# Recommendation model: embedding row sums, pairwise products and a three-layer head

A Trainium2 kernel in raw Bass, and a series of changes to it. Each change is traced through the code, then its result is given.

The kernel scores 2048 samples with 39 embedding features, in eight steps of 256 samples. Nine large tables are gathered row by row by the GPSIMD engine; the other thirty are streamed through four `piece` slots, reduced to row sums, and looked up with one-hot matmuls built from digit features. Forty turns look up the first four steps before the main loop; the first four steps of that loop look up the remaining four while the dense layers run. The vector engine forms the pair products, and the tensor engine runs the layers, the first two on values split into a high and a low part. Each engine runs its own program, and counting semaphores alone order the shared SBUF buffers and PSUM banks between engines.

## The inputs

The reference program's inputs, by name, type and shape:

~~~text
dense_ctx: float32 [2048, 16]
ids: int32 [2048, 39]
tbl_0: float32 [1000, 64]
tbl_1: float32 [1000, 64]
tbl_2: float32 [12500, 64]
tbl_3: float32 [1250, 64]
tbl_4: float32 [12500, 64]
tbl_5: float32 [125000, 64]
tbl_6: float32 [125000, 64]
tbl_7: float32 [12500, 64]
tbl_8: float32 [12500, 64]
tbl_9: float32 [1000, 64]
tbl_10: float32 [125000, 64]
tbl_11: float32 [1250, 64]
tbl_12: float32 [1250, 64]
tbl_13: float32 [1000, 64]
tbl_14: float32 [1250, 64]
tbl_15: float32 [1250, 64]
tbl_16: float32 [1000, 64]
tbl_17: float32 [1000, 64]
tbl_18: float32 [1250, 64]
tbl_19: float32 [1000, 64]
tbl_20: float32 [1250, 64]
tbl_21: float32 [12500, 64]
tbl_22: float32 [12500, 64]
tbl_23: float32 [1000, 64]
tbl_24: float32 [1000, 64]
tbl_25: float32 [1250, 64]
tbl_26: float32 [1000, 64]
tbl_27: float32 [1250, 64]
tbl_28: float32 [1000, 64]
tbl_29: float32 [12500, 64]
tbl_30: float32 [1250, 64]
tbl_31: float32 [1250, 64]
tbl_32: float32 [1000, 64]
tbl_33: float32 [1000, 64]
tbl_34: float32 [1250, 64]
tbl_35: float32 [1000, 64]
tbl_36: float32 [1000, 64]
tbl_37: float32 [1250, 64]
tbl_38: float32 [1250, 64]
W_top1: float32 [757, 512]
b_top1: float32 [512]
W_top2: float32 [512, 256]
b_top2: float32 [256]
W_top3: float32 [256, 1]
~~~

## The kernel

This version passes the check below.

~~~python
import numpy as np
import concourse.bass as bass
from concourse import mybir
from contextlib import ExitStack
P = 128
B = 2048
T = B // P
VOCAB = [1000, 1000, 12500, 1250, 12500, 125000, 125000, 12500, 12500, 1000, 125000, 1250, 1250,
         1000, 1250, 1250, 1000, 1000, 1250, 1000, 1250, 12500, 12500, 1000, 1000, 1250, 1000, 1250,
         1000, 12500, 1250, 1250, 1000, 1000, 1250, 1000, 1000, 1250, 1250]
NF = len(VOCAB)
D = 64
ND = NF // 2
NPAIR = NF * ND
NDENSE = 16
K1 = 6
COLS = K1 * P
N1 = 512
N2 = 256
M1 = N1 // P
M2 = N2 // P
TT = 2
NB = TT * P
STEPS = T // TT
N_BIG = 1
AHEAD = 4
ROWS_PER_PIECE = 32
PIECE_SLOTS = 4
ON_SCALAR = (8,)
ROW_TURNS = (14, 15)
BIG_TURNS = (16, 24, 30, 32)
ON_TENSOR = (3, 5, 7)
BIG_AFTER = {4: (0,), 6: (1,), 8: (2, 3)}
A_RING = 2
HOT_RING = 4
SEL_RING = 3
SMALL_LOW = 32
BIG_LOW = P
BIG_COLS = -(-12500 // BIG_LOW)
def plan():
    big = [f for f in range(NF) if VOCAB[f] > 1250]
    big.sort(key=lambda f: VOCAB[f])
    streamed, gathered = big[:N_BIG], big[N_BIG:]
    left = sorted((f for f in range(NF) if VOCAB[f] <= 1250), key=lambda f: -VOCAB[f])
    groups = []
    while left:
        group, used = [], 0
        for f in list(left):
            need = -(-VOCAB[f] // SMALL_LOW)
            if len(group) < P // SMALL_LOW and used + need <= P:
                group.append((f, used))
                used += need
                left.remove(f)
        groups.append(group)
    return gathered, streamed, groups
GATHERED, STREAMED, GROUPS = plan()
NG = len(GATHERED)
NS = len(GROUPS)
NQ = NS + N_BIG
ORDER = GATHERED + [f for group in GROUPS for f, _ in group] + STREAMED
F = NF - NG
KF = 4 * F + 1
SMALL = F - N_BIG
BASE = [sum(len(g) for g in GROUPS[:q]) for q in range(NQ)]
LANES = P // AHEAD
ONE_AT = P - 1
assert N_BIG == 1 and F <= LANES and BASE[NS - 1] + 4 <= LANES
BIG_PIECES = [min(ROWS_PER_PIECE, BIG_COLS - c) for c in range(0, BIG_COLS, ROWS_PER_PIECE)]
CENTRE = (P // 2, BIG_COLS // 2)
def build(nc, ids, dense, tables, small_rows, big_rows, coef, const, w1, w2, b2, w3, out):
    f32 = mybir.dt.float32
    f32r = mybir.dt.float32r
    i32 = mybir.dt.int32
    ALU = mybir.AluOpType
    ACT = mybir.ActivationFunctionType
    AX = mybir.AxisListType
    with ExitStack() as ctx:
        def sb(name, shape, dt=f32):
            return ctx.enter_context(nc.sbuf_tensor(name, shape, dt))
        def bank(name):
            return ctx.enter_context(nc.psum_tensor(name, [P, 2 * NB], f32))
        def sem(name):
            return ctx.enter_context(nc.semaphore(name))
        ids_sb = sb("ids_sb", [P, T, NF], i32)
        index = sb("index", [P, 2, TT, NG], i32)
        rows = sb("rows", [P, 2, TT, NG * D])
        digits = sb("digits", [P, T, 2 * F], i32)
        feat = sb("feat", [P, T, KF])
        featT = sb("featT", [P, T * P], f32r)
        coef_raw = sb("coef_raw", [P, NQ * 2 * P], mybir.dt.int16)
        coef_sb = sb("coef_sb", [P, NQ, 2, P], f32r)
        const_sb = sb("const_sb", [P, const.shape[1]])
        blocks = const_sb[:, 0:4 * NS].rearrange("p (q j) -> p q j", j=4)
        halves = const_sb[:, 4 * NS + 5:4 * NS + 7]
        centre = const_sb[:, 4 * NS + 7:4 * NS + 7 + 2 * F]
        windows = sb("windows", [P, 2, 2 * P + 4])
        windows_r = sb("windows_r", [P, 2, 2 * P + 4], f32r)
        looked_T = sb("looked_T", [P, NB])
        piece = sb("piece", [P, PIECE_SLOTS, ROWS_PER_PIECE * D])
        sums = sb("sums", [P, NS, SMALL_LOW])
        table = sb("table", [P, NQ, P])
        table_hi, table_lo = sb("table_hi", [P, NQ, P], f32r), sb("table_lo", [P, NQ, P], f32r)
        onehot = sb("onehot", [P, HOT_RING, 2, NB], f32r)
        kept = sb("kept", [P, SEL_RING, NB])
        kept_parts = sb("kept_parts", [P, 2, 2, NB], f32r)
        s = sb("s", [P, T, NF + ND])
        z = sb("z", [P, 2, TT, COLS])
        dense_sb = sb("dense_sb", [P, T, NDENSE])
        ident = sb("ident", [P, P])
        w1_raw = sb("w1_raw", [P, K1, N1])
        w2_raw = sb("w2_raw", [P, M1, N2])
        w1_hi, w1_lo = sb("w1_hi", [P, K1, N1], f32r), sb("w1_lo", [P, K1, N1], f32r)
        w2_hi, w2_lo = sb("w2_hi", [P, M1, N2], f32r), sb("w2_lo", [P, M1, N2], f32r)
        b2_sb = sb("b2_sb", [P, M2])
        w3_sb = sb("w3_sb", [P, M2])
        zt_hi, zt_lo = sb("zt_hi", [P, K1 * NB], f32r), sb("zt_lo", [P, K1 * NB], f32r)
        h1_hi, h1_lo = sb("h1_hi", [P, M1 * NB], f32r), sb("h1_lo", [P, M1 * NB], f32r)
        h2 = sb("h2", [P, M2, NB])
        y = sb("y", [P, T])
        zt_ps = [bank("zt_ps0"), bank("zt_ps1")]
        h1_ps = [bank("h1_ps0"), bank("h1_ps1")]
        h2_ps = bank("h2_ps")
        a_ps = bank("a_ps")
        sel_ps = bank("sel_ps")
        s_ps = bank("s_ps")
        a_banks = [a_ps, h2_ps]
        sel_banks = [sel_ps, h1_ps[0], h1_ps[1]]
        looked_ps = s_ps[:, 0:NB]
        first_ps = zt_ps[0][0:LANES, 0:NB]
        back_first = zt_ps[1][:, 0:NB].rearrange("p (t e f) -> p t e f", t=TT, f=LANES)
        back_ps = s_ps[:, NB:2 * NB].rearrange("p (t e f) -> p t e f", t=TT, f=LANES)
        featT_banks = [zt_ps[0], zt_ps[1], zt_ps[1], zt_ps[1]]
        row_ps = zt_ps[1][:, NB:NB + len(ON_TENSOR) * SMALL_LOW]
        ids_in, const_in = sem("ids_in"), sem("const_in")
        coef_in = [sem("coef_in0"), sem("coef_in1")]
        w1_in = [sem("w1_in0"), sem("w1_in1")]
        piece_in = [sem(f"piece_in{n}") for n in range(PIECE_SLOTS)]
        dense_in, w2_in, small_in, y_out = sem("dense_in"), sem("w2_in"), sem("small_in"), sem("y_out")
        gathered = [sem("gathered0"), sem("gathered1")]
        ident_zero, ident_made, pad_made, index_made = (sem("ident_zero"), sem("ident_made"),
                                                        sem("pad_made"), sem("index_made"))
        digits_made, feat_made, featT_done, featT_made = (sem("digits_made"), sem("feat_made"),
                                                          sem("featT_done"), sem("featT_made"))
        coef_made, table_zero, ones_made = sem("coef_made"), sem("table_zero"), sem("ones_made")
        windows_zero, windows_made = sem("windows_zero"), sem("windows_made")
        piece_summed, row_summed, tensor_summed = (sem("piece_summed"), sem("row_summed"),
                                                   sem("tensor_summed"))
        table_made, table_hi_made, table_split = (sem("table_made"), sem("table_hi_made"),
                                                  sem("table_split"))
        a_done, onehot_made, sel_done, kept_made = (sem("a_done"), sem("onehot_made"), sem("sel_done"),
                                                    sem("kept_made"))
        looked_done, looked_copied = sem("looked_done"), sem("looked_copied")
        back_done, looked_made = sem("back_done"), sem("looked_made")
        summed, s_doubled, z_made, dense_copied = (sem("summed"), sem("s_doubled"), sem("z_made"),
                                                   sem("dense_copied"))
        w1_hi_made, w2_hi_made, w1_split, w2_split = (sem("w1_hi_made"), sem("w2_hi_made"),
                                                      sem("w1_split"), sem("w2_split"))
        zt_done, zt_hi_made, zt_lo_made = sem("zt_done"), sem("zt_hi_made"), sem("zt_lo_made")
        h1_done, h1_hi_made, h1_lo_made = sem("h1_done"), sem("h1_hi_made"), sem("h1_lo_made")
        h2_done, h2_made, y_done, y_made = sem("h2_done"), sem("h2_made"), sem("y_done"), sem("y_made")
        pieces = []
        for q in range(NS):
            pieces.append((q, 0, SMALL_LOW))
            for c in BIG_AFTER.get(q, ()):
                pieces.append((NS, ROWS_PER_PIECE * c, BIG_PIECES[c]))
        assert len(pieces) == NS + len(BIG_PIECES)
        def piece_of(q, c=0):
            return [n for n, (of, _, _) in enumerate(pieces) if of == q][c]
        def summed_by_vector(n):
            return sum(2 if q < NS else 1 for q, _, _ in pieces[:n + 1] if q not in ON_SCALAR + ON_TENSOR)
        def summed_by_scalar(n):
            return SMALL_LOW * sum(q in ON_SCALAR for q, _, _ in pieces[:n + 1])
        def summed_by_tensor(n):
            return sum(q in ON_TENSOR for q, _, _ in pieces[:n + 1])
        LAST = NQ - 2
        turns = [(q, e) for q in range(LAST) for e in range(AHEAD)]
        turns += [(q, 0) for q in (LAST, LAST + 1)]
        FIRST_DONE = len(turns) - 1
        turns += [(q, e) for e in range(1, AHEAD) for q in (LAST, LAST + 1)]
        def first_turn(q):
            return [of for of, _ in turns].index(q)
        def share(n, q, total, start, count):
            turn = n - (first_turn(q) - start)
            if not 0 <= turn < count:
                return range(0)
            return range(total * turn // count, total * (turn + 1) // count)
        COEF_FIRST = 2 * 2 * P
        LOOKING = STEPS - AHEAD
        block = ctx.enter_context(nc.Block())
        @block.sync
        def _(sp):
            sp.dma_start(ids_sb[:, :, :], ids.rearrange("(p t) f -> p t f", t=T)).then_inc(ids_in, 16)
            sp.dma_start(const_sb[:, :], const).then_inc(const_in, 16)
            for n, (q, col, count) in enumerate(pieces):
                if n == 0:
                    sp.dma_start(coef_raw[0:KF, 0:COEF_FIRST], coef[:, 0:COEF_FIRST]).then_inc(
                        coef_in[0], 16)
                if n == 1:
                    sp.dma_start(coef_raw[0:KF, COEF_FIRST:], coef[:, COEF_FIRST:]).then_inc(
                        coef_in[1], 16)
                if n >= PIECE_SLOTS:
                    if pieces[n - PIECE_SLOTS][0] in ON_SCALAR:
                        sp.wait_ge(row_summed, summed_by_scalar(n - PIECE_SLOTS))
                    elif pieces[n - PIECE_SLOTS][0] in ON_TENSOR:
                        sp.wait_ge(tensor_summed, summed_by_tensor(n - PIECE_SLOTS))
                    else:
                        sp.wait_ge(piece_summed, summed_by_vector(n - PIECE_SLOTS))
                src = (small_rows[q] if q < NS
                       else big_rows[q - NS][:, col * D:(col + count) * D])
                sp.dma_start(piece[:, n % PIECE_SLOTS, 0:count * D], src).then_inc(
                    piece_in[n % PIECE_SLOTS], 16)
            w1_chunks = w1.rearrange("(k p) n -> p k n", p=P)
            for half in range(2):
                part = slice(half * K1 // 2, (half + 1) * K1 // 2)
                sp.dma_start(w1_raw[:, part, :], w1_chunks[:, part, :]).then_inc(w1_in[half], 16)
            sp.dma_start(dense_sb[:, :, :], dense.rearrange("(p t) d -> p t d", t=T)).then_inc(dense_in, 16)
            sp.dma_start(w2_raw[:, :, :], w2.rearrange("(k p) n -> p k n", p=P)).then_inc(w2_in, 16)
            sp.dma_start(b2_sb[:, :], b2).then_inc(small_in, 16)
            sp.dma_start(w3_sb[:, :], w3).then_inc(small_in, 16)
            sp.wait_ge(y_made, STEPS)
            sp.dma_start(out.rearrange("(p t) o -> p (t o)", t=T), y[:, :]).then_inc(y_out, 16)
            sp.wait_ge(y_out, 16)
        @block.gpsimd
        def _(pool):
            def gather(g, slot):
                nc.gpsimd.tensor_copy(index[:, slot, :, :],
                                      ids_sb[:, bass.ds(g * TT, TT), 0:NG]).then_inc(index_made, 1)
                pool.wait_ge(index_made, g + 1)
                pool.nop(nofuse=True)
                for t in range(TT):
                    for f in range(NG):
                        nc.gpsimd.indirect_dma_start(
                            out=rows[:, slot, t, f * D:(f + 1) * D], out_offset=None, in_=tables[f],
                            in_offset=bass.IndirectOffsetOnAxis(ap=index[:, slot, t, f:f + 1], axis=0),
                        ).then_inc(gathered[slot], 16)
            nc.gpsimd.memset(ident[:, :], 0.0).then_inc(ident_zero, 1)
            pool.wait_ge(ident_zero, 1)
            nc.gpsimd.affine_select(out=ident[:, :], in_=ident[:, :], compare_op=ALU.not_equal, fill=1.0,
                                    base=0, pattern=[[-1, P]], channel_multiplier=1).then_inc(ident_made, 1)
            nc.gpsimd.memset(windows[:, :, :], 0.0).then_inc(windows_zero, 1)
            nc.gpsimd.memset(z[:, :, :, NPAIR + NDENSE:NPAIR + NDENSE + 1], 1.0).then_inc(pad_made, 1)
            nc.gpsimd.memset(z[:, :, :, NPAIR + NDENSE + 1:COLS], 0.0).then_inc(pad_made, 1)
            pool.wait_ge(ids_in, 16)
            gather(0, 0)
            gather(1, 1)
            with pool.Fori(0, (STEPS - 2) // 2) as i:
                for slot in range(2):
                    g = 2 * i + 2 + slot
                    pool.wait_ge(summed, TT * (g - 1))
                    gather(g, slot)
        @block.vector
        def _(dve):
            def make_digits():
                dve.wait_ge(ids_in, 16)
                small, big = ids_sb[:, :, NG:NF - N_BIG], ids_sb[:, :, NF - N_BIG:NF]
                nc.vector.tensor_scalar(digits[:, :, SMALL:F], big, BIG_LOW - 1, None,
                                        ALU.bitwise_and).then_inc(digits_made, 1)
                nc.vector.tensor_scalar(digits[:, :, F + SMALL:2 * F], big, 7, None,
                                        ALU.logical_shift_right).then_inc(digits_made, 1)
                nc.vector.tensor_scalar(digits[:, :, 0:SMALL], small, 5, None,
                                        ALU.logical_shift_right).then_inc(digits_made, 1)
                nc.vector.tensor_scalar(digits[:, :, F:F + SMALL], small, SMALL_LOW - 1, None,
                                        ALU.bitwise_and).then_inc(digits_made, 1)
                dve.wait_ge(const_in, 16)
                dve.wait_ge(digits_made, 4)
            def features_of(half):
                now = slice(half * T // 2, (half + 1) * T // 2)
                nc.vector.tensor_tensor(feat[:, now, 0:2 * F], digits[:, now, :],
                                        centre.unsqueeze(1).broadcast_to((P, T // 2, 2 * F)),
                                        ALU.subtract).then_inc(feat_made, 1)
                dve.wait_ge(feat_made, 2 + 2 * half)
                nc.vector.tensor_tensor(feat[:, now, 2 * F:4 * F], feat[:, now, 0:2 * F],
                                        feat[:, now, 0:2 * F], ALU.mult).then_inc(feat_made, 1)
            def sum_part(q, n, col, count):
                dve.wait_ge(piece_in[n % PIECE_SLOTS], 16 * (n // PIECE_SLOTS + 1))
                at = col if q < NS else 0
                to = sums[:, q, col:col + count] if q < NS else table[:, q, col:col + count]
                nc.vector.tensor_reduce(
                    to, piece[:, n % PIECE_SLOTS, at * D:(at + count) * D].rearrange("p (r d) -> p r d", d=D),
                    axis=AX.X, op=ALU.add).then_inc(piece_summed, 1)
            def sum_half(q, half):
                sum_part(q, piece_of(q), half * SMALL_LOW // 2, SMALL_LOW // 2)
            def sum_big(c):
                sum_part(NS, piece_of(NS, c), ROWS_PER_PIECE * c, BIG_PIECES[c])
            def place(q):
                own = sums[:, q, :]
                if q in ON_SCALAR:
                    dve.wait_ge(row_summed, summed_by_scalar(piece_of(q)))
                elif q in ON_TENSOR:
                    dve.wait_ge(tensor_summed, summed_by_tensor(piece_of(q)))
                    at = ON_TENSOR.index(q) * SMALL_LOW
                    own = row_ps[:, at:at + SMALL_LOW]
                else:
                    dve.wait_ge(piece_summed, summed_by_vector(piece_of(q)))
                nc.vector.tensor_tensor(
                    table[:, q, :].rearrange("p (j c) -> p j c", j=4),
                    own.unsqueeze(1).broadcast_to((P, 4, SMALL_LOW)),
                    blocks[:, q, :].unsqueeze(2).broadcast_to((P, 4, SMALL_LOW)),
                    ALU.mult).then_inc(table_made, 1)
            def table_high(q):
                if q < NS:
                    dve.wait_ge(table_made, q + 1)
                else:
                    dve.wait_ge(table_zero, 1)
                    dve.wait_ge(piece_summed, summed_by_vector(len(pieces) - 1))
                nc.vector.tensor_copy(table_hi[:, q, :], table[:, q, :]).then_inc(table_hi_made, 1)
            def table_low(q):
                dve.wait_ge(table_hi_made, q + 1)
                nc.vector.tensor_tensor(table_lo[:, q, :], table[:, q, :], table_hi[:, q, :].bitcast(f32),
                                        ALU.subtract).then_inc(table_split, 1)
            def keep(n):
                dve.wait_ge(sel_done, n + 1)
                nc.vector.tensor_tensor(kept[:, n % SEL_RING, :], onehot[:, n % HOT_RING, 1, :].bitcast(f32),
                                        sel_banks[n % SEL_RING][:, 0:NB], ALU.mult).then_inc(kept_made, 1)
            def keep_parts(n, slot):
                dve.wait_ge(sel_done, n + 1)
                nc.vector.tensor_tensor(kept_parts[:, slot, :, :],
                                        onehot[:, slot, 1:2, :].bitcast(f32).broadcast_to((P, 2, NB)),
                                        sel_ps[:, :].rearrange("p (h b) -> p h b", h=2),
                                        ALU.mult).then_inc(kept_made, 1)
            def row_sums(g, slot, t, uses):
                dve.wait_ge(gathered[slot], TT * NG * 16 * uses)
                nc.vector.tensor_reduce(s[:, bass.ds(g * TT + t, 1), 0:NG],
                                        rows[:, slot, t, :].rearrange("p (o f d) -> p o f d", o=1, d=D),
                                        axis=AX.X, op=ALU.add).then_inc(summed, 1)
            def double(g, looks):
                dve.wait_ge(summed, TT * (g + 1))
                dve.wait_ge(looked_made, TT * looks)
                nc.vector.tensor_copy(s[:, bass.ds(g * TT, TT), NF:NF + ND],
                                      s[:, bass.ds(g * TT, TT), 0:ND]).then_inc(s_doubled, 1)
                dve.wait_ge(s_doubled, g + 1)
            def pairs(g, slot, t):
                window = bass.AP(s, 1, [[T * (NF + ND), P], [NF + ND, T], [1, ND], [1, NF]])
                now = bass.ds(g * TT + t, 1)
                nc.vector.tensor_tensor(
                    z[:, slot, t:t + 1, 0:NPAIR].rearrange("p t (d i) -> p t d i", d=ND),
                    s[:, now, 0:NF].unsqueeze(2).broadcast_to((P, 1, ND, NF)),
                    window[:, now], ALU.mult).then_inc(z_made, 1)
            def zt_low(g, parity, c):
                dve.wait_ge(zt_hi_made, 3 * g + c + 1)
                part = slice(2 * c * NB, 2 * (c + 1) * NB)
                nc.vector.tensor_tensor(zt_lo[:, part], zt_ps[(3 * parity + c) % 2][:, :],
                                        zt_hi[:, part].bitcast(f32), ALU.subtract).then_inc(zt_lo_made, 1)
            def h1_low(g, c):
                dve.wait_ge(h1_hi_made, 2 * g + c + 1)
                part = slice(2 * c * NB, 2 * (c + 1) * NB)
                nc.vector.scalar_tensor_tensor(out=h1_lo[:, part], in0=h1_ps[c][:, :], scalar=0.0,
                                               in1=h1_hi[:, part].bitcast(f32),
                                               op0=ALU.max, op1=ALU.subtract).then_inc(h1_lo_made, 1)
            def step(g, parity, looking, uses, looks):
                def keeps(first, last):
                    if looking:
                        for q in range(first, last):
                            keep_parts(AHEAD * NQ + g * NQ + q, q % 2)
                more = looking or g + 1 < STEPS
                fetched = looking or g + 2 < STEPS
                nxt = 1 - parity
                keeps(0, 3)
                h1_low(g, 0)
                if more:
                    double(g + 1, looks)
                    pairs(g + 1, nxt, 0)
                keeps(3, 4)
                if more:
                    pairs(g + 1, nxt, 1)
                keeps(4, 5)
                if fetched and looking:
                    row_sums(g + 2, parity, 0, uses)
                keeps(5, 6)
                if fetched and looking:
                    row_sums(g + 2, parity, 1, uses)
                keeps(6, 7)
                h1_low(g, 1)
                if more:
                    zt_low(g + 1, nxt, 0)
                keeps(7, 8)
                if more:
                    zt_low(g + 1, nxt, 1)
                keeps(8, NQ)
                if more:
                    zt_low(g + 1, nxt, 2)
                if fetched and not looking:
                    for t in range(TT):
                        row_sums(g + 2, parity, t, uses)
            def w1_low(half):
                part = slice(half * K1 // 2, (half + 1) * K1 // 2)
                dve.wait_ge(w1_hi_made, half + 1)
                nc.vector.tensor_tensor(w1_lo[:, part, :], w1_raw[:, part, :], w1_hi[:, part, :].bitcast(f32),
                                        ALU.subtract).then_inc(w1_split, 1)
            nc.vector.memset(feat[:, :, 4 * F:KF], 1.0).then_inc(feat_made, 1)
            nc.vector.memset(table[:, NS:NQ, BIG_COLS:P], 0.0).then_inc(table_zero, 1)
            make_digits()
            features_of(0)
            for half in range(2):
                sum_half(0, half)
            place(0)
            table_high(0)
            table_low(0)
            features_of(1)
            dve.wait_ge(windows_zero, 1)
            nc.vector.tensor_copy(windows[:, 0, ONE_AT:ONE_AT + 4],
                                  const_sb[:, 4 * NS:4 * NS + 4]).then_inc(ones_made, 1)
            nc.vector.tensor_copy(windows[:, 1, ONE_AT:ONE_AT + 1],
                                  const_sb[:, 4 * NS + 4:4 * NS + 5]).then_inc(ones_made, 1)
            for n, (q, e) in enumerate(turns[:FIRST_DONE + 1]):
                ahead = q + 1
                if ahead < NS:
                    if e < 2 and ahead not in ON_SCALAR + ON_TENSOR:
                        sum_half(ahead, e)
                    if e == 2:
                        place(ahead)
                    if e == 3:
                        table_high(ahead)
                        table_low(ahead)
                if n in BIG_TURNS:
                    sum_big(BIG_TURNS.index(n))
                if n == BIG_TURNS[-1]:
                    table_high(NS)
                    table_low(NS)
                if n in ROW_TURNS:
                    row_sums(0, 0, ROW_TURNS.index(n), 1)
                keep(n)
            keep(FIRST_DONE + 1)
            keep(FIRST_DONE + 2)
            keep(FIRST_DONE + 3)
            double(0, 1)
            pairs(0, 0, 0)
            keep(FIRST_DONE + 4)
            pairs(0, 0, 1)
            for n in range(FIRST_DONE + 5, len(turns)):
                keep(n)
            w1_low(0)
            zt_low(0, 0, 0)
            w1_low(1)
            zt_low(0, 0, 1)
            zt_low(0, 0, 2)
            dve.wait_ge(w2_hi_made, 1)
            nc.vector.tensor_tensor(w2_lo[:, :, :], w2_raw[:, :, :], w2_hi[:, :, :].bitcast(f32),
                                    ALU.subtract).then_inc(w2_split, 1)
            for t in range(TT):
                row_sums(1, 1, t, 1)
            with dve.Fori(0, LOOKING // 2) as i:
                for j in range(2):
                    step(2 * i + j, j, True, i + 2, 2 * i + j + 2)
            for g in range(LOOKING, STEPS):
                step(g, g % 2, False, g // 2 + 2, min(g, LOOKING) + 2)
        @block.scalar
        def _(act):
            def one_hot(n, bank_, slot):
                act.wait_ge(a_done, n + 1)
                nc.scalar.activation(onehot[:, slot, :, :].rearrange("p a b -> p (a b)"), bank_[:, :],
                                     ACT.Relu).then_inc(onehot_made, 1)
            def copy_looked(source, lanes, count):
                act.wait_ge(looked_done, count)
                nc.scalar.activation(looked_T[0:lanes, :], source, ACT.Copy).then_inc(looked_copied, 1)
            def place_looked(g, source, lane, steps, count):
                act.wait_ge(back_done, count)
                for t in range(TT):
                    nc.scalar.activation(
                        s[:, bass.ds(g * TT, steps * TT), NG:NF].rearrange(
                            "p (e t) f -> p e t f", t=TT)[:, :, t, :],
                        source[:, t, lane:lane + steps, 0:F], ACT.Copy).then_inc(looked_made, 1)
            def w1_high(half):
                part = slice(half * K1 // 2, (half + 1) * K1 // 2)
                act.wait_ge(w1_in[half], 16)
                nc.scalar.activation(w1_hi[:, part, :], w1_raw[:, part, :], ACT.Copy).then_inc(w1_hi_made, 1)
            def coefs(first, last, half):
                act.wait_ge(coef_in[half], 16)
                nc.scalar.activation(coef_sb[0:KF, :, :, :].rearrange("p q a m -> p (q a m)")[:, first:last],
                                     coef_raw[0:KF, first:last], ACT.Copy).then_inc(coef_made, 1)
            def feature_copy(c):
                act.wait_ge(featT_done, c + 1)
                nc.scalar.activation(featT[0:KF, c * 4 * P:(c + 1) * 4 * P], featT_banks[c][0:KF, :],
                                     ACT.Copy).then_inc(featT_made, 1)
            def sum_rows(q, rows_):
                slot = piece_of(q) % PIECE_SLOTS
                act.wait_ge(piece_in[slot], 16 * (piece_of(q) // PIECE_SLOTS + 1))
                for row in rows_:
                    there = piece[:, slot, row * D:(row + 1) * D]
                    nc.scalar.activation(there, there, ACT.Copy,
                                         accum_out=sums[:, q, row:row + 1]).then_inc(row_summed, 1)
            def dense_copy(g, slot):
                nc.scalar.activation(z[:, slot, :, NPAIR:NPAIR + NDENSE], dense_sb[:, bass.ds(g * TT, TT), :],
                                     ACT.Copy).then_inc(dense_copied, 1)
            def zt_high(g, parity, c):
                act.wait_ge(zt_done, 3 * g + c + 1)
                nc.scalar.activation(zt_hi[:, 2 * c * NB:2 * (c + 1) * NB],
                                     zt_ps[(3 * parity + c) % 2][:, :], ACT.Copy).then_inc(zt_hi_made, 1)
            def h1_high(g, c):
                act.wait_ge(h1_done, 2 * g + c + 1)
                nc.scalar.activation(h1_hi[:, 2 * c * NB:2 * (c + 1) * NB], h1_ps[c][:, :],
                                     ACT.Relu).then_inc(h1_hi_made, 1)
            def step(g, parity, looking, more):
                def hots(first, last):
                    if looking:
                        for q in range(first, last):
                            n = AHEAD * NQ + g * NQ + q
                            act.wait_ge(kept_made, n - 1)
                            one_hot(n, a_ps, q % 2)
                hots(0, 3)
                h1_high(g, 0)
                if more:
                    dense_copy(g + 1, 1 - parity)
                hots(3, 7)
                h1_high(g, 1)
                hots(7, 8)
                if more:
                    zt_high(g + 1, 1 - parity, 0)
                    zt_high(g + 1, 1 - parity, 1)
                hots(8, NQ)
                if more:
                    zt_high(g + 1, 1 - parity, 2)
                if looking:
                    copy_looked(looked_ps[0:LANES, :], LANES, g + 3)
                act.wait_ge(h2_done, g + 1)
                for m in range(M2):
                    nc.scalar.activation(h2[:, m, :], h2_ps[:, m * NB:(m + 1) * NB], ACT.Relu,
                                         bias=b2_sb[:, m:m + 1]).then_inc(h2_made, 1)
                if looking:
                    place_looked(g + AHEAD, back_ps, 0, 1, g + 3)
                act.wait_ge(y_done, g + 1)
                nc.scalar.activation(y[:, bass.ds(g * TT, TT)], h2_ps[:, 0:TT], ACT.Copy).then_inc(y_made, 1)
            feature_copy(0)
            coefs(0, COEF_FIRST, 0)
            feature_copy(1)
            for n, (q, e) in enumerate(turns):
                if n == 1:
                    coefs(COEF_FIRST, NQ * 2 * P, 1)
                if n == 2:
                    act.wait_ge(ones_made, 2)
                    nc.scalar.activation(windows_r[:, :, :], windows[:, :, :],
                                         ACT.Copy).then_inc(windows_made, 1)
                if n == FIRST_DONE + 6:
                    place_looked(0, back_first, 0, 1, 1)
                if n >= HOT_RING:
                    act.wait_ge(kept_made, n - HOT_RING + 1)
                one_hot(n, a_banks[n % A_RING], n % HOT_RING)
                if n in (3, first_turn(LAST) - 1):
                    feature_copy(2 if n == 3 else 3)
                if n == FIRST_DONE + 4:
                    copy_looked(first_ps, LANES, 1)
                for summed_group in ON_SCALAR:
                    rows_ = share(n, summed_group, SMALL_LOW, 10, 8)
                    if rows_:
                        sum_rows(summed_group, rows_)
            copy_looked(looked_ps, P, 2)
            w1_high(0)
            act.wait_ge(dense_in, 16)
            dense_copy(0, 0)
            zt_high(0, 0, 0)
            w1_high(1)
            zt_high(0, 0, 1)
            place_looked(1, back_ps, 1, AHEAD - 1, 2)
            act.wait_ge(w2_in, 16)
            nc.scalar.activation(w2_hi[:, :, :], w2_raw[:, :, :], ACT.Copy).then_inc(w2_hi_made, 1)
            zt_high(0, 0, 2)
            act.wait_ge(small_in, 32)
            with act.Fori(0, LOOKING // 2) as i:
                for j in range(2):
                    step(2 * i + j, j, True, True)
            for g in range(LOOKING, STEPS):
                step(g, g % 2, False, g + 1 < STEPS)
        @block.tensor
        def _(pe):
            def select_inputs(q, g, bank_):
                for side in range(2):
                    last = nc.tensor.matmul(bank_[:, side * NB:(side + 1) * NB], coef_sb[0:KF, q, side, :],
                                            featT[0:KF, bass.ds(g * NB, NB)], start=True, stop=True)
                last.then_inc(a_done, 1)
            def select(n, q):
                for half, part in enumerate((table_hi, table_lo)):
                    last = nc.tensor.matmul(sel_banks[n % SEL_RING][:, 0:NB], part[:, q, :],
                                            onehot[:, n % HOT_RING, 0, :], start=(half == 0), stop=(half == 1))
                last.then_inc(sel_done, 1)
            def select_parts(q, slot):
                for half, part in enumerate((table_hi, table_lo)):
                    last = nc.tensor.matmul(sel_ps[:, half * NB:(half + 1) * NB], part[:, q, :],
                                            onehot[:, slot, 0, :], start=True, stop=True)
                last.then_inc(sel_done, 1)
            def window(q, values, lane, lanes):
                first = ONE_AT - BASE[q] - lane
                return values[:, int(q >= NS), first:first + lanes]
            def collect(n, q, e):
                of_first = [n for n, (_, e) in enumerate(turns) if e == 0]
                of_others = [n for n, (_, e) in enumerate(turns) if e > 0]
                numbers, to, lane, lanes = ((of_first, first_ps, 0, LANES) if e == 0 else
                                            (of_others, looked_ps, e * LANES, P))
                last = nc.tensor.matmul(to, window(q, windows, lane, lanes), kept[:, n % SEL_RING, :],
                                        start=(n == numbers[0]), stop=(n == numbers[-1]))
                if n == numbers[-1]:
                    last.then_inc(looked_done, 1)
            def sum_rows(q, chunks):
                slot = piece_of(q) % PIECE_SLOTS
                pe.wait_ge(piece_in[slot], 16 * (piece_of(q) // PIECE_SLOTS + 1))
                at = ON_TENSOR.index(q) * SMALL_LOW
                pe.wait_ge(featT_made, 3)
                if at > 0:
                    pe.wait_ge(table_made, ON_TENSOR[ON_TENSOR.index(q) - 1] + 1)
                for c in chunks:
                    last = nc.tensor.matmul(row_ps[:, at + 2 * c:at + 2 * c + 2],
                                            piece[:, slot, c * P:(c + 1) * P], halves, start=True, stop=True)
                if c == SMALL_LOW // 2 - 1:
                    last.then_inc(tensor_summed, 1)
            def collect_parts(q, slot):
                for half in range(2):
                    last = nc.tensor.matmul(looked_ps[0:LANES, :], window(q, windows_r, 0, LANES),
                                            kept_parts[:, slot, half, :], start=(q == 0 and half == 0),
                                            stop=(q == NQ - 1 and half == 1))
                return last
            def turn_back(target, count):
                pe.wait_ge(looked_copied, count)
                for t in range(TT):
                    last = nc.tensor.transpose(target[:, t, :, :].rearrange("p e f -> p (e f)"),
                                               looked_T[:, t * P:(t + 1) * P], ident[:, :])
                last.then_inc(back_done, 1)
            def turn_first():
                pe.wait_ge(looked_copied, 1)
                for t in range(TT):
                    last = nc.tensor.transpose(zt_ps[1][:, t * P:t * P + LANES],
                                               looked_T[0:LANES, t * P:(t + 1) * P],
                                               ident[0:LANES, 0:LANES])
                last.then_inc(back_done, 1)
            def transpose_z(g, parity, c, first=False):
                if not (first and c < 2):
                    pe.wait_ge(zt_lo_made, 3 * g + c - 1)
                for k in range(2):
                    for t in range(TT):
                        last = nc.tensor.transpose(
                            zt_ps[(3 * parity + c) % 2][:, (k * TT + t) * P:(k * TT + t + 1) * P],
                            z[:, parity, t, (2 * c + k) * P:(2 * c + k + 1) * P], ident[:, :])
                last.then_inc(zt_done, 1)
            def product(out_ap, lhs, rhs, n_chunks, chunks, m):
                terms = [(0, 0), (0, 1), (1, 0)]
                for k in chunks:
                    for a, b in terms:
                        last = nc.tensor.matmul(out_ap, lhs[a][:, k, m * P:(m + 1) * P],
                                                rhs[b][:, k * NB:(k + 1) * NB],
                                                start=(k == 0 and (a, b) == terms[0]),
                                                stop=(k == n_chunks - 1 and (a, b) == terms[-1]))
                return last
            def first_layer(m, half):
                last = product(h1_ps[m // 2][:, (m % 2) * NB:(m % 2 + 1) * NB], (w1_hi, w1_lo),
                               (zt_hi, zt_lo), K1, range(3 * half, 3 * half + 3), m)
                if m % 2 and half:
                    last.then_inc(h1_done, 1)
            def second_layer(m, half):
                last = product(h2_ps[:, m * NB:(m + 1) * NB], (w2_hi, w2_lo), (h1_hi, h1_lo), M1,
                               range(2 * half, 2 * half + 2), m)
                if m == M2 - 1 and half:
                    last.then_inc(h2_done, 1)
            def head(g):
                pe.wait_ge(zt_lo_made, 3 * g + 2)
                first_layer(0, 0)
            def step(g, parity, looking, more):
                def look(q):
                    if not looking:
                        return
                    n = AHEAD * NQ + g * NQ + q
                    pe.wait_ge(onehot_made, n + 1)
                    if q + 1 < NQ:
                        select_inputs(q + 1, g + AHEAD, a_ps)
                    if q > 0:
                        pe.wait_ge(kept_made, n)
                    select_parts(q, q % 2)
                    if q == 1:
                        pe.wait_ge(looked_made, TT * (g + 2))
                    if q > 0:
                        collect_parts(q - 1, (q - 1) % 2)
                if looking:
                    select_inputs(0, g + AHEAD, a_ps)
                pe.wait_ge(zt_lo_made, 3 * (g + 1))
                for n in range(1, 2 * M1):
                    first_layer(n // 2, n % 2)
                    look(n - 1)
                if more:
                    pe.wait_ge(z_made, TT * (g + 2))
                    pe.wait_ge(dense_copied, g + 2)
                    transpose_z(g + 1, 1 - parity, 0)
                    transpose_z(g + 1, 1 - parity, 1)
                look(7)
                pe.wait_ge(h1_lo_made, 2 * g + 1)
                second_layer(0, 0)
                look(8)
                pe.wait_ge(h1_lo_made, 2 * (g + 1))
                second_layer(0, 1)
                look(9)
                if more:
                    transpose_z(g + 1, 1 - parity, 2)
                second_layer(1, 0)
                if looking:
                    pe.wait_ge(kept_made, AHEAD * NQ + (g + 1) * NQ)
                    collect_parts(NQ - 1, (NQ - 1) % 2).then_inc(looked_done, 1)
                second_layer(1, 1)
                if more:
                    head(g + 1)
                if looking:
                    turn_back(back_ps, g + 3)
                pe.wait_ge(h2_made, M2 * (g + 1))
                for t in range(TT):
                    for m in range(M2):
                        last = nc.tensor.matmul(h2_ps[:, t:t + 1], h2[:, m, t * P:(t + 1) * P],
                                                w3_sb[:, m:m + 1], start=(m == 0), stop=(m == M2 - 1))
                last.then_inc(y_done, 1)
            def turn_features(c):
                pe.wait_ge(feat_made, 3 if c < 2 else 5)
                if c == 3:
                    pe.wait_ge(featT_made, 3)
                    pe.wait_ge(table_made, max(ON_TENSOR) + 1)
                for t in range(4):
                    last = nc.tensor.transpose(featT_banks[c][0:KF, t * P:(t + 1) * P],
                                               feat[:, 4 * c + t, :], ident[:, :])
                last.then_inc(featT_done, 1)
            pe.wait_ge(ident_made, 1)
            turn_features(0)
            turn_features(1)
            pe.wait_ge(featT_made, 2)
            pe.wait_ge(coef_made, 1)
            for n in range(A_RING):
                select_inputs(*turns[n], a_banks[n])
            for n, (q, e) in enumerate(turns):
                pe.wait_ge(onehot_made, n + 1)
                later = n + A_RING
                if later < len(turns):
                    if turns[later][0] == 2 and turns[later][1] == 0:
                        pe.wait_ge(coef_made, 2)
                    select_inputs(*turns[later], a_banks[later % A_RING])
                if n == FIRST_DONE + 4:
                    pe.wait_ge(featT_made, 4)
                    turn_first()
                if n >= SEL_RING:
                    pe.wait_ge(kept_made, n - SEL_RING + 1)
                if n == first_turn(q):
                    pe.wait_ge(table_split, q + 1)
                select(n, q)
                if n in (0, first_turn(LAST) - 4):
                    turn_features(2 if n == 0 else 3)
                if n == 2:
                    pe.wait_ge(ones_made, 2)
                    pe.wait_ge(const_in, 16)
                if n >= 2:
                    pe.wait_ge(kept_made, n - 1)
                    collect(n - 2, *turns[n - 2])
                for summed_group in ON_TENSOR:
                    chunks = share(n, summed_group, SMALL_LOW // 2, 8, 6)
                    if chunks:
                        sum_rows(summed_group, chunks)
            for n in range(len(turns) - 2, len(turns)):
                pe.wait_ge(kept_made, n + 1)
                collect(n, *turns[n])
            pe.wait_ge(pad_made, 2)
            pe.wait_ge(z_made, TT)
            pe.wait_ge(dense_copied, 1)
            transpose_z(0, 0, 0, first=True)
            transpose_z(0, 0, 1, first=True)
            turn_back(back_ps, 2)
            transpose_z(0, 0, 2, first=True)
            pe.wait_ge(w1_split, 2)
            head(0)
            pe.wait_ge(windows_made, 1)
            pe.wait_ge(w2_split, 1)
            with pe.Fori(0, LOOKING // 2) as i:
                for j in range(2):
                    step(2 * i + j, j, True, True)
            for g in range(LOOKING, STEPS):
                step(g, g % 2, False, g + 1 < STEPS)
def pair_rows():
    number = {}
    for i in range(NF):
        for j in range(i + 1, NF):
            number[i, j] = len(number)
    found = []
    for d in range(1, ND + 1):
        for i in range(NF):
            a, b = ORDER[i], ORDER[(i + d) % NF]
            found.append(number[min(a, b), max(a, b)])
    return found
def coefficients():
    c = np.zeros((KF, NQ, 2, P), np.int16)
    def put(q, side, at, feature, p):
        c[side * F + feature, q, side, at] = 2 * p
        c[(2 + side) * F + feature, q, side, at] = -1
        c[4 * F, q, side, at] = 1 - p * p
    feature = 0
    for q, group in enumerate(GROUPS):
        for j, (f, base) in enumerate(group):
            for v in range(-(-VOCAB[f] // SMALL_LOW)):
                put(q, 0, base + v, feature, v)
            for v in range(SMALL_LOW):
                put(q, 1, j * SMALL_LOW + v, feature, v)
            feature += 1
    for x in range(N_BIG):
        for v in range(P):
            put(NS + x, 0, v, SMALL + x, v - CENTRE[0])
        for v in range(BIG_COLS):
            put(NS + x, 1, v, SMALL + x, v - CENTRE[1])
    return c.reshape(KF, -1)
def constants():
    blocks = np.zeros((P, NS, 4), np.float32)
    for q, group in enumerate(GROUPS):
        for j, (f, base) in enumerate(group):
            blocks[base:base + -(-VOCAB[f] // SMALL_LOW), q, j] = 1
    ones4 = np.zeros((P, 4), np.float32)
    for j in range(4):
        ones4[j * SMALL_LOW:(j + 1) * SMALL_LOW, j] = 1
    centre = np.zeros((P, 2 * F), np.float32)
    centre[:, SMALL:F] = CENTRE[0]
    centre[:, F + SMALL:] = CENTRE[1]
    one = np.ones((P, 1), np.float32)
    halves = np.zeros((P, 2), np.float32)
    for h in range(2):
        halves[h * D:(h + 1) * D, h] = 1
    return np.concatenate([blocks.reshape(P, -1), ones4, one, halves, centre], axis=1)
def kernel(**inputs):
    import concourse.bacc as bacc
    from concourse.bass_utils import run_bass_kernel_spmd as run
    nc = bacc.Bacc("TRN2", target_bir_lowering=False, num_devices=1)
    arrays = {}
    def put(name, a):
        a = np.ascontiguousarray(a)
        arrays[f"in_{name}"] = a
        return nc.dram_tensor(f"in_{name}", a.shape, mybir.dt.from_np(a.dtype), kind="ExternalInput").ap()
    w1 = np.asarray(inputs["W_top1"])
    laid = np.zeros((COLS, N1), w1.dtype)
    laid[:NPAIR] = w1[pair_rows()]
    laid[NPAIR:NPAIR + NDENSE] = w1[NPAIR:]
    laid[NPAIR + NDENSE] = np.asarray(inputs["b_top1"])
    small = np.zeros((NS, P, SMALL_LOW * D), np.float32)
    for q, group in enumerate(GROUPS):
        for f, base in group:
            flat = np.asarray(inputs[f"tbl_{f}"]).reshape(-1)
            small[q, base:].reshape(-1)[:flat.size] = flat
        if q in ON_TENSOR:
            small[q] = small[q].reshape(P, SMALL_LOW // 2, 2, D).transpose(2, 3, 1, 0).reshape(P, -1)
    big = np.zeros((N_BIG, P, BIG_COLS, D), np.float32)
    for x, f in enumerate(STREAMED):
        padded = np.zeros((BIG_COLS * BIG_LOW, D), np.float32)
        padded[:VOCAB[f]] = np.asarray(inputs[f"tbl_{f}"])
        big[x] = padded.reshape(BIG_COLS, BIG_LOW, D).transpose(1, 0, 2)
    args = [put("ids", np.asarray(inputs["ids"])[:, ORDER]), put("dense_ctx", inputs["dense_ctx"]),
            [put(f"tbl_{f}", inputs[f"tbl_{f}"]) for f in GATHERED],
            put("small", small), put("big", big.reshape(N_BIG, P, BIG_COLS * D)),
            put("coef", coefficients()), put("const", constants()),
            put("w1", laid), put("w2", inputs["W_top2"]),
            put("b2", np.asarray(inputs["b_top2"]).reshape(M2, P).T),
            put("w3", np.asarray(inputs["W_top3"]).reshape(M2, P).T)]
    out = nc.dram_tensor("out_0", (B, 1), mybir.dt.float32, kind="ExternalOutput").ap()
    build(nc, *args, out)
    r = run(nc, [arrays], core_ids=[0])
    return r.results[0]["out_0"]
~~~

## The check

Each version is built for the chip and then run in the instruction-level simulator with its race detector on. The run must end, and the outputs must be finite and agree with the reference within bounds. A version can fail by a data race (a PSUM bank conflict among them), a semaphore race, a deadlock, NaN or inf, wrong values, a read of memory that it has not written, or a refusal by the build. The simulator fills memory that was never written with NaN and refuses most reads of bytes that still belong to an earlier tile.

## Change 1, to the kernel above

~~~diff
--- before.py
+++ after.py
@@ -26,11 +26,11 @@
 AHEAD = 4
 ROWS_PER_PIECE = 32
 PIECE_SLOTS = 4
-ON_SCALAR = (8,)
-ROW_TURNS = (14, 15)
-BIG_TURNS = (16, 24, 30, 32)
-ON_TENSOR = (3, 5, 7)
-BIG_AFTER = {4: (0,), 6: (1,), 8: (2, 3)}
+ON_SCALAR = (5, 8)
+ON_TENSOR = (3, 6)
+STREAM = (0, 1, 2, 3, 5, 4, 6, "big", "big", 8, 7, "big", "big")
+BIG_TURNS = {16: 0, 17: 1, 20: 2, 21: 3, 28: 4, 29: 5, 31: 6}
+ROW_TURNS = {14: (0, 0), 15: (0, 1), 32: (1, 0), 33: (1, 1)}
 A_RING = 2
 HOT_RING = 4
 SEL_RING = 3
@@ -158,16 +158,19 @@
         zt_done, zt_hi_made, zt_lo_made = sem("zt_done"), sem("zt_hi_made"), sem("zt_lo_made")
         h1_done, h1_hi_made, h1_lo_made = sem("h1_done"), sem("h1_hi_made"), sem("h1_lo_made")
         h2_done, h2_made, y_done, y_made = sem("h2_done"), sem("h2_made"), sem("y_done"), sem("y_made")
-        pieces = []
-        for q in range(NS):
-            pieces.append((q, 0, SMALL_LOW))
-            for c in BIG_AFTER.get(q, ()):
-                pieces.append((NS, ROWS_PER_PIECE * c, BIG_PIECES[c]))
-        assert len(pieces) == NS + len(BIG_PIECES)
+        pieces, col = [], 0
+        for q in STREAM:
+            if q == "big":
+                pieces.append((NS, col, min(ROWS_PER_PIECE, BIG_COLS - col)))
+                col += ROWS_PER_PIECE
+            else:
+                pieces.append((q, 0, SMALL_LOW))
+        assert len(pieces) == NS + len(BIG_PIECES) and col >= BIG_COLS
         def piece_of(q, c=0):
             return [n for n, (of, _, _) in enumerate(pieces) if of == q][c]
         def summed_by_vector(n):
-            return sum(2 if q < NS else 1 for q, _, _ in pieces[:n + 1] if q not in ON_SCALAR + ON_TENSOR)
+            return sum((2 if count > ROWS_PER_PIECE // 2 else 1) for q, _, count in pieces[:n + 1]
+                       if q not in ON_SCALAR + ON_TENSOR)
         def summed_by_scalar(n):
             return SMALL_LOW * sum(q in ON_SCALAR for q, _, _ in pieces[:n + 1])
         def summed_by_tensor(n):
@@ -273,15 +276,16 @@
                                         feat[:, now, 0:2 * F], ALU.mult).then_inc(feat_made, 1)
             def sum_part(q, n, col, count):
                 dve.wait_ge(piece_in[n % PIECE_SLOTS], 16 * (n // PIECE_SLOTS + 1))
-                at = col if q < NS else 0
+                at = col - pieces[n][1]
                 to = sums[:, q, col:col + count] if q < NS else table[:, q, col:col + count]
                 nc.vector.tensor_reduce(
                     to, piece[:, n % PIECE_SLOTS, at * D:(at + count) * D].rearrange("p (r d) -> p r d", d=D),
                     axis=AX.X, op=ALU.add).then_inc(piece_summed, 1)
             def sum_half(q, half):
                 sum_part(q, piece_of(q), half * SMALL_LOW // 2, SMALL_LOW // 2)
-            def sum_big(c):
-                sum_part(NS, piece_of(NS, c), ROWS_PER_PIECE * c, BIG_PIECES[c])
+            def sum_big(part):
+                col = part * ROWS_PER_PIECE // 2
+                sum_part(NS, piece_of(NS, part // 2), col, min(ROWS_PER_PIECE // 2, BIG_COLS - col))
             def place(q):
                 own = sums[:, q, :]
                 if q in ON_SCALAR:
@@ -413,12 +417,13 @@
                         table_high(ahead)
                         table_low(ahead)
                 if n in BIG_TURNS:
-                    sum_big(BIG_TURNS.index(n))
-                if n == BIG_TURNS[-1]:
+                    sum_big(BIG_TURNS[n])
+                if n == max(BIG_TURNS) + 1:
                     table_high(NS)
                     table_low(NS)
                 if n in ROW_TURNS:
-                    row_sums(0, 0, ROW_TURNS.index(n), 1)
+                    g, t = ROW_TURNS[n]
+                    row_sums(g, g, t, 1)
                 keep(n)
             keep(FIRST_DONE + 1)
             keep(FIRST_DONE + 2)
@@ -430,15 +435,13 @@
             for n in range(FIRST_DONE + 5, len(turns)):
                 keep(n)
             w1_low(0)
+            w1_low(1)
             zt_low(0, 0, 0)
-            w1_low(1)
             zt_low(0, 0, 1)
             zt_low(0, 0, 2)
             dve.wait_ge(w2_hi_made, 1)
             nc.vector.tensor_tensor(w2_lo[:, :, :], w2_raw[:, :, :], w2_hi[:, :, :].bitcast(f32),
                                     ALU.subtract).then_inc(w2_split, 1)
-            for t in range(TT):
-                row_sums(1, 1, t, 1)
             with dve.Fori(0, LOOKING // 2) as i:
                 for j in range(2):
                     step(2 * i + j, j, True, i + 2, 2 * i + j + 2)
@@ -537,8 +540,12 @@
                 one_hot(n, a_banks[n % A_RING], n % HOT_RING)
                 if n in (3, first_turn(LAST) - 1):
                     feature_copy(2 if n == 3 else 3)
+                if n == FIRST_DONE + 3:
+                    w1_high(0)
                 if n == FIRST_DONE + 4:
                     copy_looked(first_ps, LANES, 1)
+                if n == FIRST_DONE + 6:
+                    w1_high(1)
                 for summed_group in ON_SCALAR:
                     rows_ = share(n, summed_group, SMALL_LOW, 10, 8)
                     if rows_:
@@ -548,7 +555,6 @@
             act.wait_ge(dense_in, 16)
             dense_copy(0, 0)
             zt_high(0, 0, 0)
-            w1_high(1)
             zt_high(0, 0, 1)
             place_looked(1, back_ps, 1, AHEAD - 1, 2)
             act.wait_ge(w2_in, 16)
@@ -741,7 +747,7 @@
                     pe.wait_ge(kept_made, n - 1)
                     collect(n - 2, *turns[n - 2])
                 for summed_group in ON_TENSOR:
-                    chunks = share(n, summed_group, SMALL_LOW // 2, 8, 6)
+                    chunks = share(n, summed_group, SMALL_LOW // 2, 10, 8)
                     if chunks:
                         sum_rows(summed_group, chunks)
             for n in range(len(turns) - 2, len(turns)):
~~~

The change reorders the piece stream, reassigns groups among engines, halves the big sums, and moves `row_sums` for batch 1 and `w1` work earlier. Two things are to be checked: whether the `piece_summed` counts from `summed_by_vector` match the vector engine's order of sums under `STREAM`, and whether every write of `w1_hi` by `w1_high` is ordered against `w1_low`'s reads.

Under `STREAM` the pieces summed by the vector engine are groups 0, 1, 2, 4, two big pieces, group 7, and two big pieces. Each adds 2 to `summed_by_vector`, except the last, whose two columns add 1: 2, 4, 6, 8, 10, 12, 14, 16, 17. The vector engine sums group 0 first, then group 1 in turns 0 and 1, group 2 in 4 and 5, group 4 in 12 and 13, big halves in 16, 17, 20 and 21, group 7 in 24 and 25, and big parts in 28, 29 and 31. The order and the counts agree.

`w1_high(0)` is added at turn 36, `w1_high(1)` at 39, and the old `w1_high(0)` after `copy_looked(looked_ps, P, 2)` stays. `w1_low(0)` needs `w1_hi_made` at 1, given in turn 36, and follows `keep(39)`. The later `w1_high(0)` waits for `w1_in[0]`, already full, behind `looked_done` at 2, which rests on `kept_made` at 40. That covers `keep(39)` and not `w1_low(0)`. Chunks 0 to 2 are rewritten unordered with the read, a data race. The rewritten values are equal, so only the detector's rule is broken.

Verdict: it fails with a data race.

Result: the version failed with a data race.

~~~text
RaceCondition: Single-core race (core 0)
WRITE(w1_hi) without proper synchronization with prior op READ(w1_hi) which is DVE instruction #106, but this WRITE is only synchronized with DVE instructions through #105.
Prior Instruction I-571 : DVE TensorTensor wait:S[w1_hi_made]>=1 out=[dt.float32r@w1_lo_set:[[3072, 128], [1, 1536]]] in=[dt.float32@w1_raw_set:[[3072, 128], [1, 1536]], dt.float32@w1_hi_set:[[3072, 128], [1, 1536]]] op=AluOpType.subtract  update:S[w1_split]++1
Current Instruction I-1117 : ACT Activation wait:S[w1_in0]>=16 out=[dt.float32r@w1_hi_set:[[3072, 128], [1, 1536]]] in=[dt.float32@w1_raw_set:[[3072, 128], [1, 1536]], 0, 1, 0] func=ActivationFunctionType.Copy  update:S[w1_hi_made]++1
~~~

## Change 2, to the kernel above

~~~diff
--- before.py
+++ after.py
@@ -26,11 +26,11 @@
 AHEAD = 4
 ROWS_PER_PIECE = 32
 PIECE_SLOTS = 4
-ON_SCALAR = (8,)
-ROW_TURNS = (14, 15)
-BIG_TURNS = (16, 24, 30, 32)
-ON_TENSOR = (3, 5, 7)
-BIG_AFTER = {4: (0,), 6: (1,), 8: (2, 3)}
+ON_SCALAR = (5, 8)
+ON_TENSOR = (3, 6)
+STREAM = (0, 1, 2, 3, 5, 4, 6, "big", "big", 8, 7, "big", "big")
+BIG_TURNS = {16: 0, 17: 1, 20: 2, 21: 3, 28: 4, 29: 5, 31: 6}
+ROW_TURNS = {14: (0, 0), 15: (0, 1), 32: (1, 0), 33: (1, 1)}
 A_RING = 2
 HOT_RING = 4
 SEL_RING = 3
@@ -158,16 +158,19 @@
         zt_done, zt_hi_made, zt_lo_made = sem("zt_done"), sem("zt_hi_made"), sem("zt_lo_made")
         h1_done, h1_hi_made, h1_lo_made = sem("h1_done"), sem("h1_hi_made"), sem("h1_lo_made")
         h2_done, h2_made, y_done, y_made = sem("h2_done"), sem("h2_made"), sem("y_done"), sem("y_made")
-        pieces = []
-        for q in range(NS):
-            pieces.append((q, 0, SMALL_LOW))
-            for c in BIG_AFTER.get(q, ()):
-                pieces.append((NS, ROWS_PER_PIECE * c, BIG_PIECES[c]))
-        assert len(pieces) == NS + len(BIG_PIECES)
+        pieces, col = [], 0
+        for q in STREAM:
+            if q == "big":
+                pieces.append((NS, col, min(ROWS_PER_PIECE, BIG_COLS - col)))
+                col += ROWS_PER_PIECE
+            else:
+                pieces.append((q, 0, SMALL_LOW))
+        assert len(pieces) == NS + len(BIG_PIECES) and col >= BIG_COLS
         def piece_of(q, c=0):
             return [n for n, (of, _, _) in enumerate(pieces) if of == q][c]
         def summed_by_vector(n):
-            return sum(2 if q < NS else 1 for q, _, _ in pieces[:n + 1] if q not in ON_SCALAR + ON_TENSOR)
+            return sum((2 if count > ROWS_PER_PIECE // 2 else 1) for q, _, count in pieces[:n + 1]
+                       if q not in ON_SCALAR + ON_TENSOR)
         def summed_by_scalar(n):
             return SMALL_LOW * sum(q in ON_SCALAR for q, _, _ in pieces[:n + 1])
         def summed_by_tensor(n):
@@ -273,15 +276,16 @@
                                         feat[:, now, 0:2 * F], ALU.mult).then_inc(feat_made, 1)
             def sum_part(q, n, col, count):
                 dve.wait_ge(piece_in[n % PIECE_SLOTS], 16 * (n // PIECE_SLOTS + 1))
-                at = col if q < NS else 0
+                at = col - pieces[n][1]
                 to = sums[:, q, col:col + count] if q < NS else table[:, q, col:col + count]
                 nc.vector.tensor_reduce(
                     to, piece[:, n % PIECE_SLOTS, at * D:(at + count) * D].rearrange("p (r d) -> p r d", d=D),
                     axis=AX.X, op=ALU.add).then_inc(piece_summed, 1)
             def sum_half(q, half):
                 sum_part(q, piece_of(q), half * SMALL_LOW // 2, SMALL_LOW // 2)
-            def sum_big(c):
-                sum_part(NS, piece_of(NS, c), ROWS_PER_PIECE * c, BIG_PIECES[c])
+            def sum_big(part):
+                col = part * ROWS_PER_PIECE // 2
+                sum_part(NS, piece_of(NS, part // 2), col, min(ROWS_PER_PIECE // 2, BIG_COLS - col))
             def place(q):
                 own = sums[:, q, :]
                 if q in ON_SCALAR:
@@ -413,12 +417,13 @@
                         table_high(ahead)
                         table_low(ahead)
                 if n in BIG_TURNS:
-                    sum_big(BIG_TURNS.index(n))
-                if n == BIG_TURNS[-1]:
+                    sum_big(BIG_TURNS[n])
+                if n == max(BIG_TURNS) + 1:
                     table_high(NS)
                     table_low(NS)
                 if n in ROW_TURNS:
-                    row_sums(0, 0, ROW_TURNS.index(n), 1)
+                    g, t = ROW_TURNS[n]
+                    row_sums(g, g, t, 1)
                 keep(n)
             keep(FIRST_DONE + 1)
             keep(FIRST_DONE + 2)
@@ -430,15 +435,13 @@
             for n in range(FIRST_DONE + 5, len(turns)):
                 keep(n)
             w1_low(0)
+            w1_low(1)
             zt_low(0, 0, 0)
-            w1_low(1)
             zt_low(0, 0, 1)
             zt_low(0, 0, 2)
             dve.wait_ge(w2_hi_made, 1)
             nc.vector.tensor_tensor(w2_lo[:, :, :], w2_raw[:, :, :], w2_hi[:, :, :].bitcast(f32),
                                     ALU.subtract).then_inc(w2_split, 1)
-            for t in range(TT):
-                row_sums(1, 1, t, 1)
             with dve.Fori(0, LOOKING // 2) as i:
                 for j in range(2):
                     step(2 * i + j, j, True, i + 2, 2 * i + j + 2)
@@ -537,18 +540,20 @@
                 one_hot(n, a_banks[n % A_RING], n % HOT_RING)
                 if n in (3, first_turn(LAST) - 1):
                     feature_copy(2 if n == 3 else 3)
+                if n == FIRST_DONE + 3:
+                    w1_high(0)
                 if n == FIRST_DONE + 4:
                     copy_looked(first_ps, LANES, 1)
+                if n == FIRST_DONE + 6:
+                    w1_high(1)
                 for summed_group in ON_SCALAR:
                     rows_ = share(n, summed_group, SMALL_LOW, 10, 8)
                     if rows_:
                         sum_rows(summed_group, rows_)
             copy_looked(looked_ps, P, 2)
-            w1_high(0)
             act.wait_ge(dense_in, 16)
             dense_copy(0, 0)
             zt_high(0, 0, 0)
-            w1_high(1)
             zt_high(0, 0, 1)
             place_looked(1, back_ps, 1, AHEAD - 1, 2)
             act.wait_ge(w2_in, 16)
@@ -741,7 +746,7 @@
                     pe.wait_ge(kept_made, n - 1)
                     collect(n - 2, *turns[n - 2])
                 for summed_group in ON_TENSOR:
-                    chunks = share(n, summed_group, SMALL_LOW // 2, 8, 6)
+                    chunks = share(n, summed_group, SMALL_LOW // 2, 10, 8)
                     if chunks:
                         sum_rows(summed_group, chunks)
             for n in range(len(turns) - 2, len(turns)):
~~~

The change reorders the piece stream, reassigns groups among engines, halves the big sums, and moves `row_sums` for batch 1 and both `w1_high` calls into the turn loops. Two things are to be checked: whether the `piece_summed` counts from `summed_by_vector` release each `piece` slot only after its last read, and whether `w1_in` can arrive while the scalar engine waits in `w1_high`.

Piece `n` reuses the slot of piece `n - 4`. The vector engine's pieces are 0, 1, 2, 5, 7, 8, 10, 11 and 12, for which `summed_by_vector` gives 2, 4, 6, 8, 10, 12, 14, 16, 17. Its sums run in that order: groups 0, 1, 2 and 4 by turn 13, big halves in turns 16, 17, 20 and 21, group 7 in 24 and 25, big parts in 28, 29 and 31. Every wait on `piece_summed` that releases a slot therefore names the second half of its own piece. Pieces 3 and 6 are released by `tensor_summed` at 1 and 2, piece 4 by `row_summed` at 32.

The `w1` transfers follow piece 12, which waits for `piece_summed` at 12, raised in vector turn 21. The scalar engine enters `w1_high(0)` after `one_hot(36)`, which waited for `kept_made` at 33, so that turn is past. `tensor_summed` at 2 comes from tensor turn 21, before the `select_inputs` that feeds `one_hot(36)`. No awaited event lies behind `w1_high`, so `w1_in` arrives. Each half of `w1_hi` is written once, and `w1_low` waits for counts 1 and 2.

Verdict: it passes the check.

Result: the version passed the check.

## Change 3, to the kernel above

~~~diff
--- before.py
+++ after.py
@@ -663,7 +663,7 @@
                         pe.wait_ge(kept_made, n)
                     select_parts(q, q % 2)
                     if q == 1:
-                        pe.wait_ge(looked_made, TT * (g + 2))
+                        pe.wait_ge(looked_copied, g + 2)
                     if q > 0:
                         collect_parts(q - 1, (q - 1) % 2)
                 if looking:
@@ -725,7 +725,6 @@
                         pe.wait_ge(coef_made, 2)
                     select_inputs(*turns[later], a_banks[later % A_RING])
                 if n == FIRST_DONE + 4:
-                    pe.wait_ge(featT_made, 4)
                     turn_first()
                 if n >= SEL_RING:
                     pe.wait_ge(kept_made, n - SEL_RING + 1)
~~~

The change makes `look(1)` wait on `looked_copied` at `g + 2` instead of `looked_made`, and drops the `featT_made` wait before `turn_first`. Two things are to be checked: whether `feature_copy(3)` has finished reading `zt_ps[1]` before `turn_first` writes it, and whether `place_looked`'s reads of `back_ps` are kept apart from `collect_parts` and `turn_back` writing `s_ps`.

`feature_copy(3)` stands in the scalar engine's turn 31, and `copy_looked(first_ps, LANES, 1)` in turn 37. `turn_first` begins with `pe.wait_ge(looked_copied, 1)`, raised by that copy, and turn 37 of the tensor engine has already waited for `onehot_made` at 38. The Trainium skill's page "PSUM — Partial Sum Buffer" calls the ScalarE queue strict FIFO with attached increments firing on completion, so the read of `zt_ps[1]` is over. The same order covers the last columns of `featT`, used in the loop.

`looked_ps` and `back_ps` share the bank `s_ps`. The new wait at `g + 2` repeats the count of the preceding `turn_back`; the order comes from `pe.wait_ge(onehot_made, n + 1)` in `look`. In step 0, `look(1)` needs 42, and `one_hot(41)` follows `place_looked(1, back_ps, 1, AHEAD - 1, 2)` on the scalar engine. In step `g` it needs `42 + 10 * g`, and that `one_hot` follows the previous step's `place_looked`. All reads of `back_ps` end before `collect_parts(0, 0)`, and `turn_back` of that step comes later in the tensor engine's order and waits for `looked_copied` at `g + 3`.

Verdict: it passes the check.

Result: the version passed the check.
